# A change to a kernel

A Trainium2 kernel in Tile for eight cores. Each change is traced through the code before it is run; then its result is given, and at the end why.

## The inputs

From the reference program:

~~~python
kernel_name = 'mk_seq_postln_d2_jaxref_r8_84590e'
~~~

The reference program's inputs, by name, type and shape, before any split over the cores:

~~~text
L0_attn_x: bfloat16 [4, 1024, 128]
L0_attn_wq: bfloat16 [128, 1024]
L0_attn_wk_down: bfloat16 [128, 64]
L0_attn_wv_down: bfloat16 [128, 64]
L0_attn_wk_up: bfloat16 [32, 128]
L0_attn_wv_up: bfloat16 [32, 128]
L0_attn_wo: bfloat16 [1024, 128]
L0_ffn_rhs: bfloat16 [128, 128]
L1_attn_W_KQV: bfloat16 [384, 128]
L1_attn_W_O: bfloat16 [128, 128]
L1_ffn_W1: bfloat16 [512, 128]
L1_ffn_b1: bfloat16 [512]
L1_ffn_W2: bfloat16 [128, 512]
L1_ffn_b2: bfloat16 [128]
~~~

## The kernel

This version passes the check below. Parts that the changes do not touch are left out, as marked.

~~~python
import numpy as np
import concourse.bass as bass
import concourse.tile as tile
from concourse import mybir
from concourse.libnrt import (
    TRN2_NUM_CORES_PER_NODE,
    PhysicalAddress,
    get_dma_mask_from_physical,
    logical_to_physical_core_id,
)
BF = mybir.dt.bfloat16
F32 = mybir.dt.float32
ACTF = mybir.ActivationFunctionType
ALU = mybir.AluOpType
AX = mybir.AxisListType
ENG = mybir.EngineType
NODE = TRN2_NUM_CORES_PER_NODE
EPS = 1e-5
MAGIC = 12582912.0
GROUPS = [list(range(8))]
def input_shard_spec():
    return {}
def _phys_of(node_parity):
    return [logical_to_physical_core_id(lg, node_parity, trn_type="TRN2") for lg in range(NODE)]
def _bits(mask):
    return [e for e in range(16) if mask >> e & 1]
def _tables():
# ... lines 28 to 33 left out
    mask[0] = np.concatenate([np.tile(own, (1, 2)), np.tile(strict, (1, 2))], axis=0)
    mask[1] = np.concatenate([np.tile(own, (1, 2)), np.tile(own, (1, 2))], axis=0)
# ... lines 36 to 39 left out
    fr = np.tile(fr, (16, 1))
# ... lines 41 to 43 left out
    for p in range(128):
        qsel[p, (p // 8) % 4] = 1.0
    bsel = np.repeat(np.eye(4, dtype=np.float32)[:, :, None], 128, axis=2).astype(bf)
    return bsel, mask.astype(bf), cs.astype(bf), qsel.astype(bf)
LAT = {
    ("PE", "DVE"): 200, ("PE", "ACT"): 200, ("PE", "POOL"): 200, ("DVE", "PE"): 178, ("ACT", "PE"): 176, ("POOL", "PE"): 170,
    ("ACT", "DVE"): 155, ("DVE", "ACT"): 170, ("DVE", "DVE"): 127, ("POOL", "DVE"): 75, ("DVE", "POOL"): 155,
    ("POOL", "POOL"): 100, ("PE", "PE"): 0, ("ACT", "ACT"): 0, ("POOL", "ACT"): 100, ("ACT", "POOL"): 155,
}
class Op:
    def __init__(self, eng, dur, fn, deps, acq, rel, ready, bias):
        self.eng, self.dur, self.fn, self.acq, self.rel, self.ready, self.bias = eng, dur, fn, acq, rel, ready, bias
        self.deps = [d if isinstance(d, tuple) else (d, None) for d in deps if d is not None]
        self.users = []
        self.rank = None
class Hold:
    def __init__(self, kind):
        self.kind, self.slot, self.left = kind, None, 0
class Planner:
    def __init__(self, slots):
        self.ops = []
        self.slots = {k: list(range(n)) for k, n in slots.items()}
    def op(self, eng, dur, fn, *deps, acq=None, rel=None, ready=0, bias=0):
        o = Op(eng, dur, fn, deps, acq, rel, ready, bias)
        if rel is not None:
            rel.left += 1
        for d, _ in o.deps:
            d.users.append(o)
        self.ops.append(o)
        return o
    def lat(self, d, o, extra):
        return LAT[(d.eng, o.eng)] if extra is None else extra
    def run(self):
        for o in reversed(self.ops):
            best = 0
            for u in o.users:
                for d, e in u.deps:
                    if d is o:
                        best = max(best, u.rank + self.lat(o, u, e))
            o.rank = best + o.dur + o.bias
        free = {}
        waiting = {}
        for o in self.ops:
            waiting.setdefault(o.eng, []).append(o)
            free[o.eng] = 0
        for o in self.ops:
            o.end = None
        t, left = 0, len(self.ops)
        releases = []
        while left:
            progressed = False
            nxt = []
            for r in list(releases):
                if r[0] <= t:
                    r[1].left -= 1
                    if r[1].left == 0:
                        self.slots[r[1].kind].append(r[1].slot)
                        self.slots[r[1].kind].sort()
                    releases.remove(r)
                else:
                    nxt.append(r[0])
            for eng, lst in waiting.items():
                if free[eng] > t:
                    nxt.append(free[eng])
                    continue
                cand = []
                for o in lst:
                    if any(d.end is None for d, _ in o.deps):
                        continue
                    rt = max([o.ready] + [d.end + self.lat(d, o, e) for d, e in o.deps])
                    if rt > t:
                        nxt.append(rt)
                        continue
                    if o.acq is not None and not self.slots[o.acq.kind]:
                        continue
                    cand.append(o)
                if cand:
                    o = max(cand, key=lambda c: c.rank)
                    lst.remove(o)
                    if o.acq is not None:
                        o.acq.slot = self.slots[o.acq.kind].pop(0)
                    o.fn()
                    o.start, o.end = t, t + o.dur
                    free[eng] = o.end
                    if o.rel is not None:
                        releases.append((o.end + 180, o.rel))
                        nxt.append(o.end + 180)
                    nxt.append(o.end)
                    left -= 1
                    progressed = True
            if not progressed:
                t = min(n for n in nxt if n > t)
def kernel(tc: tile.TileContext, ins: dict, outs: list) -> None:
# ... lines 137 to 143 left out
    ins = {k: v[tuple(slice(None) for _ in v.shape)] for k, v in ins.items()}
    pools = []
    def pool(**kw):
        g = tc.tile_pool(**kw)
        pools.append(g)
        return g.__enter__()
    K = pool(name="konst", bufs=1)
    W = pool(name="work", bufs=4)
    PP = pool(name="probs", bufs=6)
    PS = pool(name="psum", bufs=1, space=bass.MemoryType.PSUM)
    s_tiles = [PS.tile([128, 2, 512], F32, tag=f"S{i}", name=f"S{i}") for i in range(3)]
    acc_t = PS.tile([128, 512], F32, tag="acc", name="acc")
    mt_t = PS.tile([128, 512], F32, tag="mt", name="mt")
    V, A, G, T = nc.vector, nc.scalar, nc.gpsimd, nc.tensor
    def as_bf(ap):
        return ap.bitcast(BF)
    def acopy(dst, src):
        A.activation(dst, src, ACTF.Copy)
    def mm(o, l, r, start=True, stop=True, skip=False):
        T.matmul(o, lhsT=l, rhs=r, start=start, stop=stop, skip_group_check=skip)
    pid_s = nc.sync.partition_id()
    par_s, bat_s = pid_s % 2, pid_s // 2
    pid_a = nc.scalar.partition_id()
    par_a, bat_a = pid_a % 2, pid_a // 2
    x = ins["L0_attn_x"]
    xk = K.tile([128, 8, 128], BF, name="xk")
    xv = x.rearrange("b (kb r two) d -> b two r kb d", two=2, r=64)
    ident = K.tile([128, 128], BF, name="ident")
    wq = K.tile([128, 1024], BF, name="wq")
    wku = K.tile([32, 128], BF, name="wku")
    wvu = K.tile([32, 128], BF, name="wvu")
    wkd = K.tile([128, 64], BF, name="wkd")
    wvd = K.tile([128, 64], BF, name="wvd")
    xres = K.tile([128, 4, 128], BF, name="xres")
    wo = K.tile([128, 8, 128], BF, name="wo")
    rhs = K.tile([128, 128], BF, name="rhs")
    wkqv = K.tile([128, 3, 128], BF, name="wkqv")
    wo1 = K.tile([128, 128], BF, name="wo1")
    w1 = K.tile([128, 4, 128], BF, name="w1")
    w2 = K.tile([128, 512], BF, name="w2")
    b1r = K.tile([4, 128], BF, name="b1r")
    bsel = K.tile([4, 4, 128], BF, name="bsel")
    b2 = K.tile([1, 128], BF, name="b2")
    maskt = K.tile([128, 128], BF, name="maskt")
    csT = K.tile([128, 2, 2, 4, 128], BF, name="csT")
    qself = K.tile([128, 4], BF, name="qself")
    A.dma_start(out=wq[:], in_=ins["L0_attn_wq"][:, :])
    nc.sync.dma_start(out=xk[0:64, 0:2], in_=xv[bass.ds(bat_s, 1), bass.ds(par_s, 1), :, 0:2, :])
    A.dma_start(out=xk[64:128, 0:2], in_=xv[bass.ds(bat_a, 1), bass.ds(1 - par_a, 1), :, 0:2, :])
    nc.sync.dma_start(out=xk[0:64, 2:8], in_=xv[bass.ds(bat_s, 1), bass.ds(par_s, 1), :, 2:8, :])
    A.dma_start(out=xk[64:128, 2:8], in_=xv[bass.ds(bat_a, 1), bass.ds(1 - par_a, 1), :, 2:8, :])
    G.memset(ident[:], 1.0)
    G.affine_select(
        out=ident[:], in_=ident[:], pattern=[[1, 128]], compare_op=ALU.is_equal, fill=0.0, base=0, channel_multiplier=-1
    )
    G.dma_start(out=wku[:], in_=ins["L0_attn_wk_up"][:, :])
    G.dma_start(out=wkd[:], in_=ins["L0_attn_wk_down"][:, :])
    G.dma_start(out=wvd[:], in_=ins["L0_attn_wv_down"][:, :])
    nc.sync.dma_start(out=maskt[:], in_=t_mask[bass.ds(par_s, 1), :, :])
    nc.sync.dma_start(out=wvu[:], in_=ins["L0_attn_wv_up"][:, :])
    nc.sync.dma_start(out=rhs[:], in_=ins["L0_ffn_rhs"][:, :])
    nc.sync.dma_start(out=wo[:], in_=ins["L0_attn_wo"].rearrange("(h k) d -> k h d", h=8))
    xrv = x.rearrange("b (c r two) d -> b two r c d", two=2, r=128)
    nc.sync.dma_start(out=xres[:], in_=xrv[bass.ds(bat_s, 1), bass.ds(par_s, 1), :, :, :])
    nc.sync.dma_start(out=wkqv[:], in_=ins["L1_attn_W_KQV"].rearrange("(k e) d -> e k d", k=3))
    nc.sync.dma_start(out=wo1[:], in_=ins["L1_attn_W_O"][:, :])
    nc.sync.dma_start(out=qself[:], in_=t_qsel[:, :])
    for half, dyn in ((0, par_s), (1, 1 - par_s)):
        nc.sync.dma_start(out=csT[:, half], in_=t_cs[bass.ds(dyn, 1), :, :, :, :])
    nc.sync.dma_start(out=w1[:], in_=ins["L1_ffn_W1"].rearrange("(b f) e -> f b e", b=4))
    nc.sync.dma_start(out=w2[:], in_=ins["L1_ffn_W2"][:, :])
    nc.sync.dma_start(out=b1r[:], in_=ins["L1_ffn_b1"].rearrange("(b f) -> b f", b=4))
    nc.sync.dma_start(out=b2[:], in_=ins["L1_ffn_b2"].unsqueeze(0))
    nc.sync.dma_start(out=bsel[:], in_=t_bsel[:, :, :])
    pd = [K.tile([128, 2, 2, 256], BF, name=f"pd{i}") for i in range(4)]
    v0 = K.tile([128, 8, 2, 33], BF, name="v0")
    v1 = K.tile([128, 8, 16, 9], BF, name="v1")
    neghalf = K.tile([128, 1], F32, name="neghalf")
    ones_f = K.tile([128, 128], F32, name="ones_f")
    ones_b = K.tile([1, 128], BF, name="ones_b")
    x2T = K.tile([128, 4, 2, 128], BF, name="x2T")
    every = K.tile([128, 4, 8, 128], BF, name="every")
    for t in pd:
        G.memset(t[:, :, :, 0:64], 0.0)
    G.memset(v0[:, :, :, 32:33], 1.0)
    G.memset(neghalf[:], -0.5)
    G.memset(ones_f[:], 1.0)
    G.memset(ones_b[:], 1.0)
    G.memset(v1[:, :, :, 8:9], 1.0)
    G.memset(every[:], 0.0)
    P = Planner({"S": 3, "mt": 1})
    op = P.op
    def S(h):
        return s_tiles[h.slot]
    xT = K.tile([128, 8, 2, 64], BF, name="xT")
    wkuT = K.tile([128, 32], BF, name="wkuT")
    wqT = K.tile([128, 8, 128], BF, name="wqT")
    wqk = K.tile([128, 4, 2, 2, 32], BF, name="wqk")
    wkd4 = K.tile([128, 2, 2, 32], BF, name="wkd4")
    for dup in range(2):
        op("POOL", 150, lambda dup=dup: G.tensor_copy(wkd4[:, :, dup, :], wkd[:].rearrange("p (g l) -> p g l", g=2)), ready=4300)
    wkd_op = P.ops[-1]
    hq = Hold("S")
    def f():
        for h in range(8):
            T.transpose(as_bf(S(hq)[:, h // 4, 128 * (h % 4) // 2 : 128 * (h % 4) // 2 + 64]), wq[:, h * 128 : (h + 1) * 128], ident[:])
    o_wqT = op("PE", 856, f, acq=hq, ready=3200)
    hk = Hold("mt")
    o_kuT = op("PE", 107, lambda: T.transpose(as_bf(mt_t[:, 0:16]), wku[:], ident[0:32, 0:32]), acq=hk, ready=3300)
    c_kuT = op("DVE", 85, lambda: V.tensor_copy(wkuT[:], as_bf(mt_t[:, 0:16])), o_kuT, rel=hk)
    c_wq0 = op("DVE", 331, lambda: V.tensor_copy(wqT[:, 0:4].rearrange("p a b -> p (a b)"), as_bf(S(hq)[:, 0, 0:256])), o_wqT, rel=hq)
    c_wq1 = op("ACT", 478, lambda: acopy(wqT[:, 4:8].rearrange("p a b -> p (a b)"), as_bf(S(hq)[:, 1, 0:256])), o_wqT, rel=hq)
    hx0 = Hold("S")
    def f():
        for i in range(2):
            T.transpose(as_bf(S(hx0)[:, 0, 64 * i : 64 * i + 64]), xk[:, i, :], ident[:])
    o_x0 = op("PE", 214, f, acq=hx0, ready=3800)
    c_x0 = op("DVE", 198, lambda: V.tensor_copy(xT[:, 0:2].rearrange("p a h r -> p (a h r)"), as_bf(S(hx0)[:, 0, 0:128])), o_x0, rel=hx0)
    hqk = Hold("S")
    def f():
        for h in range(8):
            mm(S(hqk)[:, 0, 32 * h : 32 * h + 32], wqT[:, h, :], wkuT[:])
    o_qk = op("PE", 216, f, c_wq0, c_wq1, c_kuT, acq=hqk)
    def qk_src():
        return S(hqk)[:, 0, 0:256].rearrange("p (g j l) -> p j g l", g=2, l=32)
    c_qk0 = op("DVE", 331, lambda: V.tensor_copy(wqk[:, :, :, 0, :], qk_src()), o_qk, rel=hqk)
    c_qk1 = op("ACT", 264, lambda: acopy(wqk[:, :, :, 1, :], qk_src()), o_qk, rel=hqk)
    hx1 = Hold("S")
    def f():
        for i in range(6):
            T.transpose(as_bf(S(hx1)[:, 0, 64 * i : 64 * i + 64]), xk[:, 2 + i, :], ident[:])
    o_x1 = op("PE", 642, f, acq=hx1, ready=4700)
    c_x1 = [
        op("ACT", 372, lambda: acopy(xT[:, 2:5].rearrange("p a h r -> p (a h r)"), as_bf(S(hx1)[:, 0, 0:192])), o_x1, rel=hx1),
        op("DVE", 460, lambda: V.tensor_copy(xT[:, 5:8].rearrange("p a h r -> p (a h r)"), as_bf(S(hx1)[:, 0, 192:384])), o_x1, rel=hx1),
    ]
    k0 = K.tile([128, 1024], BF, name="k0")
    q0 = K.tile([128, 4, 4, 128], BF, name="q0")
    K0, Q0, V0 = [None] * 4, [None] * 4, [None] * 4
    def proj0(c):
        xdep = [c_x0] if c == 0 else ([c_x1[0]] if c == 1 else c_x1)
        h1, h2 = Hold("mt" if c == 0 else "S"), Hold("S")
        on_act = c <= 1
        def b1_():
            return mt_t if c == 0 else S(h1)[:, 0, :]
        def f():
            t = b1_()
            mm(t[:, 0:256], wkd4[:].rearrange("p g u l -> p (g u l)"), xT[:, 2 * c : 2 * c + 2].rearrange("p a h r -> p (a h r)"))
            for i in range(2):
                mm(t[:, 256 + 64 * i : 320 + 64 * i], xT[:, 2 * c + i].rearrange("p h r -> p (h r)"), wvd[:])
        o = op("PE", 320, f, *xdep, wkd_op, acq=h1, ready=5100)
        e = "ACT" if on_act else "DVE"
        cp = acopy if on_act else V.tensor_copy
        K0[c] = op(e, 264 if on_act else 331, lambda: cp(k0[:, c * 256 : (c + 1) * 256], b1_()[:, 0:256]), o, rel=h1)
        V0[c] = op(
            e, 158 if on_act else 198,
            lambda: cp(v0[:, 2 * c : 2 * c + 2, :, 0:32], b1_()[:, 256:384].rearrange("p (a g l) -> p a g l", a=2, g=2)),
            o, rel=h1,
        )
        def f():
            for j in range(4):
                mm(
                    S(h2)[:, j // 2, 128 * (j % 2) : 128 * (j % 2) + 128],
                    wqk[:, j].rearrange("p g u l -> p (g u l)"),
                    xT[:, 2 * c : 2 * c + 2, 0, :],
                )
        o = op("PE", 428, f, *xdep, c_qk0, c_qk1, acq=h2)
        def qcp(cp, j2):
            return lambda: cp(q0[:, c, 2 * j2 : 2 * j2 + 2].rearrange("p j r -> p (j r)"), S(h2)[:, j2, 0:256])
        Q0[c] = [
            op("DVE", 331, qcp(V.tensor_copy, 0), o, rel=h2),
            op("ACT", 264, qcp(acopy, 1), o, rel=h2) if on_act else op("DVE", 331, qcp(V.tensor_copy, 1), o, rel=h2),
        ]
    for c in range(4):
        proj0(c)
    wvo = K.tile([128, 2, 128], BF, name="wvo")
    rhsq = K.tile([128, 128], BF, name="rhsq")
    rsc_b = K.tile([128, 128], F32, name="rsc_b")
    wvuT = K.tile([128, 32], BF, name="wvuT")
    rT = K.tile([128, 128], BF, name="rT")
    def vop(dur, fn, *deps, **kw):
        return op("DVE", dur, fn, *deps, **kw)
    def quantize_ops(src, dep, n, wd):
        am = W.tile([128, 1], F32, tag="am" + n, name="am")
        sc = W.tile([128, 1], F32, tag="sc" + n, name="sc")
        ri = W.tile([128, 1], F32, tag="ri" + n, name="ri")
        y = W.tile([128, 128], F32, tag="qy" + n, name="qy")
        q = W.tile([128, 128], BF, tag="qq" + n, name="qq")
        o = vop(202, lambda: V.tensor_reduce(am[:], src, axis=AX.X, op=ALU.max, apply_absolute_value=True), dep)
        o = osc = vop(69, lambda: V.tensor_scalar(sc[:], am[:], 1e-12, 1.0 / 127.0, op0=ALU.max, op1=ALU.mult), o)
        o = vop(75, lambda: V.reciprocal(ri[:], sc[:]), o)
        o = vop(196, lambda: V.tensor_scalar(y[:], src, ri[:, 0:1], MAGIC, op0=ALU.mult, op1=ALU.add), o)
        o = vop(135, lambda: V.tensor_scalar(y[:], y[:], MAGIC + 127.0, MAGIC - 127.0, op0=ALU.min, op1=ALU.max), o)
        o = vop(135, lambda: V.tensor_scalar(q[:], y[:], MAGIC, None, op0=ALU.subtract), o)
        return o, osc, sc, q
    hA = Hold("S")
    def f():
        T.transpose(as_bf(S(hA)[:, 0, 0:16]), wvu[:], ident[0:32, 0:32])
        T.transpose(as_bf(S(hA)[:, 0, 64:128]), rhs[:], ident[:])
    o = op("PE", 134, f, acq=hA, ready=6300)
    c_vu = vop(81, lambda: V.tensor_copy(wvuT[:], as_bf(S(hA)[:, 0, 0:16])), o, rel=hA)
    c_rT = vop(131, lambda: V.tensor_copy(rT[:], as_bf(S(hA)[:, 0, 64:128])), o, rel=hA)
    o_rq, o_rsc, rsc, rq = quantize_ops(rT[:], c_rT, "r", 0)
    dg = K.tile([128, 128], F32, name="dg")
    o_dg = op("POOL", 400, lambda: G.tensor_scalar(dg[:], ident[:], rsc[:, 0:1], None, op0=ALU.mult), o_rsc)
    hB = Hold("S")
    def f():
        for g in range(2):
            for h in range(4):
                mm(S(hB)[32 * h : 32 * h + 32, 0, 128 * g : 128 * g + 128], wvuT[:], wo[:, 4 * g + h, :], skip=True)
    o = op("PE", 323, f, c_vu, acq=hB, ready=7500)
    c_wvo = vop(331, lambda: V.tensor_copy(wvo[:].rearrange("p g d -> p (g d)"), S(hB)[:, 0, 0:256]), o, rel=hB)
    hC = Hold("S")
    def f():
        T.transpose(as_bf(S(hC)[:, 0, 0:64]), rq[:], ident[:])
        mm(S(hC)[:, 0, 128:256], ones_f[:], dg[:])
    o = op("PE", 533, f, o_rq, o_dg, acq=hC)
    c_rq = vop(131, lambda: V.tensor_copy(rhsq[:], as_bf(S(hC)[:, 0, 0:64])), o, rel=hC)
    c_rsc = vop(198, lambda: V.tensor_copy(rsc_b[:], S(hC)[:, 0, 128:256]), o, rel=hC)
    wT1 = K.tile([128, 5, 128], BF, name="wT1")
    wo1T = K.tile([128, 128], BF, name="wo1T")
    hD = Hold("S")
    def f():
        for i in range(4):
            T.transpose(as_bf(S(hD)[:, 0, 64 * i : 64 * i + 64]), wkqv[:, i, :] if i < 3 else wo1[:], ident[:])
    o = op("PE", 428, f, acq=hD, ready=8800)
    c_wT = vop(
        463, lambda: V.tensor_copy(wT1[:, 0:5:2, :], as_bf(S(hD)[:, 0, 0:192]).rearrange("p (a b) -> p a b", b=128)), o, rel=hD
    )
    c_wo1 = vop(131, lambda: V.tensor_copy(wo1T[:], as_bf(S(hD)[:, 0, 192:256])), o, rel=hD)
    c_rot = None
    for i in range(2):
        d2 = wT1[:, 2 * i + 1, :].rearrange("p (a two) -> p a two", two=2)
        s2 = wT1[:, 2 * i, :].rearrange("p (a two) -> p a two", two=2)
        op("POOL", 332, lambda d2=d2, s2=s2: G.tensor_scalar(d2[:, :, 0], s2[:, :, 1], -1.0, None, op0=ALU.mult), c_wT)
        c_rot = op("POOL", 176, lambda d2=d2, s2=s2: G.tensor_copy(d2[:, :, 1], s2[:, :, 0]), c_wT, (c_rot, 0) if c_rot else None)
    w1T = K.tile([128, 4, 128], BF, name="w1T")
    w2T = K.tile([128, 4, 128], BF, name="w2T")
    c_ffw = {}
    def ternary(key, src, dst, rdy):
        n = key
        rs = K.tile([128, 1], F32, name="rs" + n)
        th = K.tile([128, 3], F32, name="th" + n)
        lo = K.tile([128, 512], BF, name="lo" + n)
        hi = K.tile([128, 512], BF, name="hi" + n)
        wt = K.tile([128, 512], BF, name="wt" + n)
        o = vop(602, lambda: V.tensor_reduce(rs[:], src, axis=AX.X, op=ALU.add, apply_absolute_value=True), ready=rdy)
        h = Hold("mt")
        o = op("PE", 60, lambda: mm(mt_t[:, 0:1], ones_f[:], rs[:]), o, acq=h)
        o = vop(69, lambda: V.tensor_scalar(th[:, 0:1], mt_t[:, 0:1], 1.0 / 65536.0, 1e-8, op0=ALU.mult, op1=ALU.max), o, rel=h)
        o1 = vop(69, lambda: V.tensor_scalar(th[:, 1:2], th[:, 0:1], -0.5, None, op0=ALU.mult), o)
        o2 = vop(69, lambda: V.tensor_scalar(th[:, 2:3], th[:, 0:1], 0.5, None, op0=ALU.mult), o)
        o1 = vop(263, lambda: V.tensor_scalar(lo[:], src, th[:, 1:2], None, op0=ALU.is_lt), o1)
        o2 = vop(263, lambda: V.tensor_scalar(hi[:], src, th[:, 2:3], None, op0=ALU.is_gt), o2)
        o = vop(335, lambda: V.tensor_tensor(wt[:], hi[:], lo[:], op=ALU.subtract), o1, o2)
        h = Hold("mt")
        def f():
            for i in range(4):
                T.transpose(as_bf(mt_t[:, 64 * i : 64 * i + 64]), wt[:, i * 128 : (i + 1) * 128], ident[:])
        o = op("PE", 428, f, o, acq=h)
        c_ffw[key] = vop(331, lambda: V.tensor_copy(dst[:].rearrange("p a b -> p (a b)"), as_bf(mt_t[:, 0:256])), o, rel=h)
    ternary("w1", w1[:].rearrange("p a b -> p (a b)"), w1T, 12000)
    ternary("w2", w2[:], w2T, 12000)
    def layernorm_ops(src, dst, dep, n, psum=False, rel=None):
        st = W.tile([128, 6], F32, tag="st" + n, name="st")
        mv = W.tile([128, 2], F32, tag="mv" + n, name="mv")
        rs = W.tile([128, 1], F32, tag="rs" + n, name="rs")
        o = vop(202, lambda: V.bn_stats(st[:], src()), dep)
        o = vop(75, lambda: V.bn_aggr(mv[:], st[:]), o)
        def f():
            G.tensor_scalar(rs[:], mv[:, 1:2], EPS, None, op0=ALU.add)
            G.tensor_tensor(rs[:], rs[:], neghalf[:], op=ALU.pow)
        o = op("POOL", 790, f, o)
        return vop(
            319 if psum else 196,
            lambda: V.tensor_scalar(dst, src(), mv[:, 0:1], rs[:, 0:1], op0=ALU.subtract, op1=ALU.mult),
            o, rel=rel,
        )
    def through_psum(pe_dur, pe_fn, deps, dve_dur, dve_fn, ready=0):
        h = Hold("mt")
        o = op("PE", pe_dur, pe_fn, *deps, acq=h, ready=ready)
        return vop(dve_dur, dve_fn, o, rel=h)
    k1 = K.tile([128, 8, 2, 64], BF, name="k1")
    q1 = K.tile([128, 4, 4, 128], BF, name="q1")
    x2 = [K.tile([128, 128], BF, name=f"x2_{c}") for c in range(4)]
    x3b = [K.tile([128, 128], BF, name=f"x3b_{c}") for c in range(4)]
    x3T = K.tile([128, 4, 128], BF, name="x3T")
    yo = [K.tile([128, 128], BF, name=f"yo{c}") for c in range(4)]
    K1, Q1, V1, X3T = [None] * 4, [None] * 4, [None] * 4, [None] * 4
    same = _phys_of(0) == _phys_of(1)
    n_arms = NODE if same else 4 * NODE
    def arm_target(arm, r):
        ph = _phys_of(arm.node_id_4 & 1)[arm.logical - arm.logical % 8 + r]
        pa = PhysicalAddress.from_phys(ph)
        return pa, get_dma_mask_from_physical(arm.pa.phys, ph)
    def xchg_x2(c):
        for arm in tc.SwitchCoreId([ENG.Pool], n=n_arms):
            pa, mask = arm_target(arm, (arm.logical % 8) ^ 1)
            eng = _bits(mask)[:16]
            cc.remote_dma(
                x2T[:, c, 1, :], x2T[:, c, 0, :], remote_sem=cc.sems[c], pid=pa.pnc, routing_id=pa.rid,
                dma_engine_mask=sum(1 << e for e in eng),
            )
            cc.wait_inc(cc.sems[c], len(eng), acquire=[x2T[:, c, 1, :]])
    def send_out(c):
        for arm in tc.SwitchCoreId([ENG.Pool], n=n_arms):
            rank = arm.logical % 8
            if rank == 0:
                G.tensor_copy(every[:, c, 0, :], yo[c][:])
                cc.wait_inc(cc.sems[4 + c], 7 * 2, acquire=[every[:, c, :, :]])
            else:
                pa, mask = arm_target(arm, 0)
                eng = _bits(mask)
                eng = [eng[(2 * rank) % len(eng)], eng[(2 * rank + 1) % len(eng)]]
                cc.remote_dma(
                    every[:, c, rank, :], yo[c][:], remote_sem=cc.sems[4 + c], pid=pa.pnc, routing_id=pa.rid,
                    dma_engine_mask=sum(1 << e for e in eng),
                )
        ov = out.rearrange("b (c r p) d -> c r b (p d)", c=4, p=2)
        nc.sync.dma_start(out=ov[c], in_=every[:, c].rearrange("q (b p) d -> q b (p d)", p=2))
    def tail0(c, on, dep):
        onf = on[:].rearrange("p h l -> p (h l)")
        oT = W.tile([128, 2, 128], BF, tag="oT", name="oT")
        r1 = W.tile([128, 128], F32, tag="r1", name="r1")
        x1 = W.tile([128, 128], F32, tag="x1", name="x1")
        qT = W.tile([128, 128], BF, tag="qT", name="qT")
        f0 = W.tile([128, 128], F32, tag="f0", name="f0")
        def f():
            for i in range(2):
                T.transpose(as_bf(mt_t[:, 64 * i : 64 * i + 64]), onf[:, i * 128 : (i + 1) * 128], ident[:])
        o = through_psum(214, f, [dep], 198, lambda: V.tensor_copy(oT[:].rearrange("p a b -> p (a b)"), as_bf(mt_t[:, 0:128])))
        def f():
            for i in range(2):
                mm(mt_t[:, 0:128], oT[:, i, :], wvo[:, i, :], start=i == 0, stop=i == 1)
        o = through_psum(214, f, [o, c_wvo], 202, lambda: V.tensor_tensor(r1[:], mt_t[:, 0:128], xres[:, c, :], op=ALU.add))
        ox1 = layernorm_ops(lambda: r1[:], x1[:], o, "a")
        o, _, sc, q = quantize_ops(x1[:], ox1, "l", 0)
# ... lines 481 to 495 left out
        qa = W.tile([128, 128], BF, tag="qa", name="qa")
        qb = W.tile([128, 128], BF, tag="qb", name="qb")
        qs_ = W.tile([128, 128], BF, tag="qs", name="qs")
        h = Hold("mt")
        def f():
            for i in range(2):
                mm(mt_t[:, i * 128 : (i + 1) * 128], wT1[:, 2 + i, :], x2T[:, c, 0, :])
# ... lines 503 to 518 left out
        ta = W.tile([128, 2, 128], BF, tag="ta", name="ta")
        tb = W.tile([128, 2, 128], BF, tag="tb", name="tb")
        hk = Hold("mt")
        def f():
            for i in range(2):
                mm(mt_t[:, i * 256 : (i + 1) * 256], wT1[:, i, :], x2T[:, c].rearrange("p h r -> p (h r)"))
# ... lines 525 to 537 left out
        def f():
            for i in range(2):
                for h_ in range(2):
                    mm(
                        mt_t[64 * h_ : 64 * h_ + 64, i * 128 : (i + 1) * 128],
                        x2T[:, c, h_, 64 * i : 64 * i + 64], wT1[:, 4, :], skip=True,
                    )
# ... lines 545 to 548 left out
    def tail1a(c, on, dep):
        aT = W.tile([128, 128], BF, tag="aT", name="aT")
        r3 = W.tile([128, 128], F32, tag="r3", name="r3")
# ... lines 552 to 560 left out
        X3T[c] = through_psum(
            107, lambda: T.transpose(as_bf(mt_t[:, 0:64]), x3b[c][:], ident[:]), [o],
            131, lambda: V.tensor_copy(x3T[:, c, :], as_bf(mt_t[:, 0:64])),
        )
    def tail1b(c, last_scores, last_exp):
        h = Hold("S")
        g = W.tile([128, 4, 128], BF, tag="g", name="g")
        def f():
            t = S(h)[:, 0, :]
            mm(t, b1r[:], bsel[:].rearrange("p b r -> p (b r)"), skip=True)
            for b in range(4):
                mm(t[:, 128 * b : 128 * b + 128], w1T[:, b, :], x3T[:, c, :], start=False, skip=True)
        o = op("PE", 855, f, X3T[c], c_ffw["w1"], (last_scores, 0), acq=h)
        o = op("ACT", 480 + (1283 if c == 0 else 0), lambda: A.activation(g[:].rearrange("p b r -> p (b r)"), S(h)[:, 0, :], ACTF.Gelu), o, last_exp)
        def f():
            t = S(h)[:, 1, 0:128]
            mm(t, ident[:], x3b[c][:], stop=False)
            mm(t, ones_b[:], b2[:], start=False, stop=False)
            for b in range(4):
                mm(t, g[:, b, :], w2T[:, b, :], start=False, stop=b == 3)
        o = op("PE", 642, f, o, c_ffw["w2"])
        o = layernorm_ops(lambda: S(h)[:, 1, 0:128], yo[c][:], o, "d", psum=True, rel=h)
        op("POOL", 400, lambda: send_out(c), o)
    pd_use, pf_use = [None] * 4, [None] * 6
    counts = {"pd": 0, "pf": 0}
    state = {"sc": None, "exp": None}
    def batch(layer, c, jobs, diag, acc):
        h = Hold("S")
        box = {}
        def f_sc():
            s = S(h)
            if diag:
                for kb, lo, hi, o0, o1 in ((2 * c + 1, 64, 128, 0, 64), (2 * c, 0, 128, 64, 192)):
                    for i, (kT, heads, q, vs) in enumerate(jobs):
                        mm(s[:, i, 0:384].rearrange("p (u w) -> p u w", u=2)[:, :, o0:o1], kT(kb), q[:, :, lo:hi])
            else:
                for i, (kT, heads, q, vs, kb) in enumerate(jobs):
                    mm(s[:, i, :].rearrange("p (u w) -> p u w", u=4), kT(kb), q)
        kdeps = (K0 if layer == 0 else K1)[: c + 1]
        qdeps = (Q0 if layer == 0 else Q1)[c]
        vdeps = (V0 if layer == 0 else V1)[: c + 1]
        o_sc = op("PE", 520, f_sc, *kdeps, *qdeps, (state["sc"], 0) if state["sc"] else None, acq=h)
        state["sc"] = o_sc
        scale = 128.0**-0.5 if layer == 0 else 8.0**-0.5
        if diag:
            n = counts["pd"]
            counts["pd"] += 1
            p = pd[n % 4]
            prev = pd_use[n % 4]
            def f_exp():
                A.activation(p[:, :, :, 64:256], S(h)[:, :, 0:384].rearrange("p i (u w) -> p i u w", u=2), ACTF.Exp, scale=scale)
# ... lines 612 to 614 left out
        else:
            n = counts["pf"]
            counts["pf"] += 1
            p = PP.tile([128, 2, 4, 128], BF, tag="pf", name="pf")
            prev = pf_use[n % 6]
            def f_exp():
                A.activation(p[:].rearrange("p i u w -> p i (u w)"), S(h)[:], ACTF.Exp, scale=scale)
# ... lines 622 to 644 left out
    for layer in range(2):
        nh, l = ((8, 33), (16, 9))[layer]
        for c in range(4):
# ... lines 648 to 678 left out
            rec = W.tile([128, nh, 1], F32, tag=f"rec{layer}", name="rec")
            on = W.tile([128, nh, l - 1], BF, tag=f"on{layer}", name="on")
# ... lines 681 to 685 left out
                ),
                o,
            )
            (tail0, tail1a)[layer](c, on, prev_norm)
    for c in range(4):
        tail1b(c, state["sc"], state["exp"])
    with tc.collective(replica_groups=GROUPS, sems=8, shared_outs=[x2T[:, :, 1, :], every[:]]) as cc:
        with tc.manual_schedule(engines={ENG.PE, ENG.Activation, ENG.DVE, ENG.Pool}):
            P.run()
    for g in reversed(pools):
        g.__exit__(None, None, None)
~~~

## The check

Each version is built for the chip and then run in the instruction-level simulator with its race detector on. The run must end, and the outputs must be finite and agree with the reference within bounds. A version can fail by a data race, a semaphore race, a deadlock, NaN or inf, wrong values, a read of memory that it has not written, or a refusal by the build. The simulator fills memory that was never written with NaN and refuses most reads of bytes that still belong to an earlier tile. Tile gives a tile its slot at its first write; tiles of one tag take their slots in the order in which the code first writes them, while other ready work may be reordered; a deadlock over slots is found when the kernel is built. The race detector takes semaphore waits and drains, with what follows from them, as order. Queue order serves between TensorE's matmuls and transposes, except in the row-tile case below; on another engine it does not order a compute instruction's write after an earlier compute instruction's read, whatever the distance. It also counts as data races, when nothing orders them, two engines on one PSUM bank and 32-partition quadrant, reads included; two matmuls from different row tiles of one tiling mode into one bank and quadrant; and two Pool instructions in which different Q7 cores both read or both write the same 16 partitions, the cores being counted from each operand's start partition. A wait on an engine's compute instruction covers its earlier compute instructions. Most reads of SBUF or PSUM bytes last written under another tensor's name are refused, padding included.

## Change 1, to the kernel above

~~~diff
--- before.py
+++ after.py
@@ -45,6 +45,9 @@
         qsel[p, (p // 8) % 4] = 1.0
     bsel = np.repeat(np.eye(4, dtype=np.float32)[:, :, None], 128, axis=2).astype(bf)
     return bsel, mask.astype(bf), cs.astype(bf), qsel.astype(bf)
+def P_DESC(o):
+    fs = o.fn.__code__.co_freevars
+    return {n: c.cell_contents for n, c in zip(fs, o.fn.__closure__ or []) if n in ("c","layer","diag")}
 LAT = {
     ("PE", "DVE"): 200, ("PE", "ACT"): 200, ("PE", "POOL"): 200, ("DVE", "PE"): 178, ("ACT", "PE"): 176, ("POOL", "PE"): 170,
     ("ACT", "DVE"): 155, ("DVE", "ACT"): 170, ("DVE", "DVE"): 127, ("POOL", "DVE"): 75, ("DVE", "POOL"): 155,
@@ -53,6 +56,10 @@
 class Op:
     def __init__(self, eng, dur, fn, deps, acq, rel, ready, bias):
         self.eng, self.dur, self.fn, self.acq, self.rel, self.ready, self.bias = eng, dur, fn, acq, rel, ready, bias
+        self.alts = None
+        if isinstance(eng, dict):
+            self.alts, self.eng = eng, next(iter(eng))
+            self.dur = eng[self.eng]
         self.deps = [d if isinstance(d, tuple) else (d, None) for d in deps if d is not None]
         self.users = []
         self.rank = None
@@ -62,9 +69,10 @@
 class Planner:
     def __init__(self, slots):
         self.ops = []
+        self.bias = 0
         self.slots = {k: list(range(n)) for k, n in slots.items()}
-    def op(self, eng, dur, fn, *deps, acq=None, rel=None, ready=0, bias=0):
-        o = Op(eng, dur, fn, deps, acq, rel, ready, bias)
+    def op(self, eng, dur, fn, *deps, acq=None, rel=None, ready=0):
+        o = Op(eng, dur, fn, deps, acq, rel, ready, self.bias)
         if rel is not None:
             rel.left += 1
         for d, _ in o.deps:
@@ -80,12 +88,12 @@
                 for d, e in u.deps:
                     if d is o:
                         best = max(best, u.rank + self.lat(o, u, e))
-            o.rank = best + o.dur + o.bias
+            o.rank = best + o.dur
         free = {}
         waiting = {}
-        for o in self.ops:
-            waiting.setdefault(o.eng, []).append(o)
-            free[o.eng] = 0
+        for eng in ("PE", "DVE", "POOL", "ACT"):
+            waiting[eng] = [o for o in self.ops if eng == o.eng or (o.alts and eng in o.alts)]
+            free[eng] = 0
         for o in self.ops:
             o.end = None
         t, left = 0, len(self.ops)
@@ -118,11 +126,15 @@
                         continue
                     cand.append(o)
                 if cand:
-                    o = max(cand, key=lambda c: c.rank)
-                    lst.remove(o)
+                    o = max(cand, key=lambda c: c.rank + c.bias)
+                    for l in waiting.values():
+                        if o in l:
+                            l.remove(o)
+                    if o.alts:
+                        o.eng, o.dur = eng, o.alts[eng]
                     if o.acq is not None:
                         o.acq.slot = self.slots[o.acq.kind].pop(0)
-                    o.fn()
+                    o.fn(eng) if o.alts else o.fn()
                     o.start, o.end = t, t + o.dur
                     free[eng] = o.end
                     if o.rel is not None:
@@ -163,8 +175,6 @@
         T.matmul(o, lhsT=l, rhs=r, start=start, stop=stop, skip_group_check=skip)
     pid_s = nc.sync.partition_id()
     par_s, bat_s = pid_s % 2, pid_s // 2
-    pid_a = nc.scalar.partition_id()
-    par_a, bat_a = pid_a % 2, pid_a // 2
     x = ins["L0_attn_x"]
     xk = K.tile([128, 8, 128], BF, name="xk")
     xv = x.rearrange("b (kb r two) d -> b two r kb d", two=2, r=64)
@@ -187,11 +197,18 @@
     maskt = K.tile([128, 128], BF, name="maskt")
     csT = K.tile([128, 2, 2, 4, 128], BF, name="csT")
     qself = K.tile([128, 4], BF, name="qself")
+    warm = K.tile([1, 2], F32, name="warm")
+    V.memset(warm[:], 0.0)
     A.dma_start(out=wq[:], in_=ins["L0_attn_wq"][:, :])
+    A.activation(warm[:, 0:1], warm[:, 1:2], ACTF.Exp)
+    A.dma_start(out=wvu[:], in_=ins["L0_attn_wv_up"][:, :])
+    A.dma_start(out=rhs[:], in_=ins["L0_ffn_rhs"][:, :])
+    A.dma_start(out=wo[:], in_=ins["L0_attn_wo"].rearrange("(h k) d -> k h d", h=8))
+    A.dma_start(out=wkqv[:], in_=ins["L1_attn_W_KQV"].rearrange("(k e) d -> e k d", k=3))
     nc.sync.dma_start(out=xk[0:64, 0:2], in_=xv[bass.ds(bat_s, 1), bass.ds(par_s, 1), :, 0:2, :])
-    A.dma_start(out=xk[64:128, 0:2], in_=xv[bass.ds(bat_a, 1), bass.ds(1 - par_a, 1), :, 0:2, :])
+    nc.sync.dma_start(out=xk[64:128, 0:2], in_=xv[bass.ds(bat_s, 1), bass.ds(1 - par_s, 1), :, 0:2, :])
     nc.sync.dma_start(out=xk[0:64, 2:8], in_=xv[bass.ds(bat_s, 1), bass.ds(par_s, 1), :, 2:8, :])
-    A.dma_start(out=xk[64:128, 2:8], in_=xv[bass.ds(bat_a, 1), bass.ds(1 - par_a, 1), :, 2:8, :])
+    nc.sync.dma_start(out=xk[64:128, 2:8], in_=xv[bass.ds(bat_s, 1), bass.ds(1 - par_s, 1), :, 2:8, :])
     G.memset(ident[:], 1.0)
     G.affine_select(
         out=ident[:], in_=ident[:], pattern=[[1, 128]], compare_op=ALU.is_equal, fill=0.0, base=0, channel_multiplier=-1
@@ -200,12 +217,8 @@
     G.dma_start(out=wkd[:], in_=ins["L0_attn_wk_down"][:, :])
     G.dma_start(out=wvd[:], in_=ins["L0_attn_wv_down"][:, :])
     nc.sync.dma_start(out=maskt[:], in_=t_mask[bass.ds(par_s, 1), :, :])
-    nc.sync.dma_start(out=wvu[:], in_=ins["L0_attn_wv_up"][:, :])
-    nc.sync.dma_start(out=rhs[:], in_=ins["L0_ffn_rhs"][:, :])
-    nc.sync.dma_start(out=wo[:], in_=ins["L0_attn_wo"].rearrange("(h k) d -> k h d", h=8))
     xrv = x.rearrange("b (c r two) d -> b two r c d", two=2, r=128)
     nc.sync.dma_start(out=xres[:], in_=xrv[bass.ds(bat_s, 1), bass.ds(par_s, 1), :, :, :])
-    nc.sync.dma_start(out=wkqv[:], in_=ins["L1_attn_W_KQV"].rearrange("(k e) d -> e k d", k=3))
     nc.sync.dma_start(out=wo1[:], in_=ins["L1_attn_W_O"][:, :])
     nc.sync.dma_start(out=qself[:], in_=t_qsel[:, :])
     for half, dyn in ((0, par_s), (1, 1 - par_s)):
@@ -222,7 +235,7 @@
     ones_f = K.tile([128, 128], F32, name="ones_f")
     ones_b = K.tile([1, 128], BF, name="ones_b")
     x2T = K.tile([128, 4, 2, 128], BF, name="x2T")
-    every = K.tile([128, 4, 8, 128], BF, name="every")
+    every = [K.tile([128, 8, 128], BF, name=f"every{c}") for c in range(4)]
     for t in pd:
         G.memset(t[:, :, :, 0:64], 0.0)
     G.memset(v0[:, :, :, 32:33], 1.0)
@@ -230,9 +243,16 @@
     G.memset(ones_f[:], 1.0)
     G.memset(ones_b[:], 1.0)
     G.memset(v1[:, :, :, 8:9], 1.0)
-    G.memset(every[:], 0.0)
     P = Planner({"S": 3, "mt": 1})
     op = P.op
+    for i in range(4):
+        for j in range(2):
+            op("POOL", 435, lambda i=i, j=j: G.memset(every[i][:, 4 * j : 4 * j + 4], 0.0), ready=4600)
+    def copy_op(n, dst, src, *deps, alts=("DVE", "ACT"), **kw):
+        durs = {"DVE": 65 + n, "ACT": 52 + 0.833 * n}
+        def f(eng):
+            (V.tensor_copy if eng == "DVE" else acopy)(dst() if callable(dst) else dst, src())
+        return op({e: int(durs[e]) for e in alts}, 0, f, *deps, **kw)
     def S(h):
         return s_tiles[h.slot]
     xT = K.tile([128, 8, 2, 64], BF, name="xT")
@@ -241,13 +261,13 @@
     wqk = K.tile([128, 4, 2, 2, 32], BF, name="wqk")
     wkd4 = K.tile([128, 2, 2, 32], BF, name="wkd4")
     for dup in range(2):
-        op("POOL", 150, lambda dup=dup: G.tensor_copy(wkd4[:, :, dup, :], wkd[:].rearrange("p (g l) -> p g l", g=2)), ready=4300)
+        op("DVE", 85, lambda dup=dup: V.tensor_copy(wkd4[:, :, dup, :], wkd[:].rearrange("p (g l) -> p g l", g=2)), ready=3900)
     wkd_op = P.ops[-1]
     hq = Hold("S")
     def f():
         for h in range(8):
             T.transpose(as_bf(S(hq)[:, h // 4, 128 * (h % 4) // 2 : 128 * (h % 4) // 2 + 64]), wq[:, h * 128 : (h + 1) * 128], ident[:])
-    o_wqT = op("PE", 856, f, acq=hq, ready=3200)
+    o_wqT = op("PE", 856, f, acq=hq, ready=3150)
     hk = Hold("mt")
     o_kuT = op("PE", 107, lambda: T.transpose(as_bf(mt_t[:, 0:16]), wku[:], ident[0:32, 0:32]), acq=hk, ready=3300)
     c_kuT = op("DVE", 85, lambda: V.tensor_copy(wkuT[:], as_bf(mt_t[:, 0:16])), o_kuT, rel=hk)
@@ -257,33 +277,36 @@
     def f():
         for i in range(2):
             T.transpose(as_bf(S(hx0)[:, 0, 64 * i : 64 * i + 64]), xk[:, i, :], ident[:])
-    o_x0 = op("PE", 214, f, acq=hx0, ready=3800)
+    o_x0 = op("PE", 214, f, acq=hx0, ready=4400)
     c_x0 = op("DVE", 198, lambda: V.tensor_copy(xT[:, 0:2].rearrange("p a h r -> p (a h r)"), as_bf(S(hx0)[:, 0, 0:128])), o_x0, rel=hx0)
     hqk = Hold("S")
     def f():
         for h in range(8):
-            mm(S(hqk)[:, 0, 32 * h : 32 * h + 32], wqT[:, h, :], wkuT[:])
-    o_qk = op("PE", 216, f, c_wq0, c_wq1, c_kuT, acq=hqk)
-    def qk_src():
-        return S(hqk)[:, 0, 0:256].rearrange("p (g j l) -> p j g l", g=2, l=32)
-    c_qk0 = op("DVE", 331, lambda: V.tensor_copy(wqk[:, :, :, 0, :], qk_src()), o_qk, rel=hqk)
-    c_qk1 = op("ACT", 264, lambda: acopy(wqk[:, :, :, 1, :], qk_src()), o_qk, rel=hqk)
+            for i in range(2):
+                mm(S(hqk)[:, i, 32 * h : 32 * h + 32], wqT[:, h, :], wkuT[:])
+    o_qk = op("PE", 432, f, c_wq0, c_wq1, c_kuT, acq=hqk)
+    def qk_src(i):
+        return S(hqk)[:, i, 0:256].rearrange("p (g j l) -> p j g l", g=2, l=32)
+    c_qk0 = op("DVE", 331, lambda: V.tensor_copy(wqk[:, :, :, 0, :], qk_src(0)), o_qk, rel=hqk)
+    c_qk1 = op("ACT", 264, lambda: acopy(wqk[:, :, :, 1, :], qk_src(1)), o_qk, rel=hqk)
     hx1 = Hold("S")
     def f():
         for i in range(6):
             T.transpose(as_bf(S(hx1)[:, 0, 64 * i : 64 * i + 64]), xk[:, 2 + i, :], ident[:])
-    o_x1 = op("PE", 642, f, acq=hx1, ready=4700)
+    o_x1 = op("PE", 642, f, acq=hx1, ready=6000)
     c_x1 = [
-        op("ACT", 372, lambda: acopy(xT[:, 2:5].rearrange("p a h r -> p (a h r)"), as_bf(S(hx1)[:, 0, 0:192])), o_x1, rel=hx1),
-        op("DVE", 460, lambda: V.tensor_copy(xT[:, 5:8].rearrange("p a h r -> p (a h r)"), as_bf(S(hx1)[:, 0, 192:384])), o_x1, rel=hx1),
+        copy_op(
+            128, xT[:, 2 * c : 2 * c + 2].rearrange("p a h r -> p (a h r)"),
+            lambda c=c: as_bf(S(hx1)[:, 0, 128 * (c - 1) : 128 * c]), o_x1, rel=hx1,
+        )
+        for c in range(1, 4)
     ]
     k0 = K.tile([128, 1024], BF, name="k0")
     q0 = K.tile([128, 4, 4, 128], BF, name="q0")
     K0, Q0, V0 = [None] * 4, [None] * 4, [None] * 4
     def proj0(c):
-        xdep = [c_x0] if c == 0 else ([c_x1[0]] if c == 1 else c_x1)
+        xdep = [c_x0] if c == 0 else [c_x1[c - 1]]
         h1, h2 = Hold("mt" if c == 0 else "S"), Hold("S")
-        on_act = c <= 1
         def b1_():
             return mt_t if c == 0 else S(h1)[:, 0, :]
         def f():
@@ -291,14 +314,10 @@
             mm(t[:, 0:256], wkd4[:].rearrange("p g u l -> p (g u l)"), xT[:, 2 * c : 2 * c + 2].rearrange("p a h r -> p (a h r)"))
             for i in range(2):
                 mm(t[:, 256 + 64 * i : 320 + 64 * i], xT[:, 2 * c + i].rearrange("p h r -> p (h r)"), wvd[:])
-        o = op("PE", 320, f, *xdep, wkd_op, acq=h1, ready=5100)
-        e = "ACT" if on_act else "DVE"
-        cp = acopy if on_act else V.tensor_copy
-        K0[c] = op(e, 264 if on_act else 331, lambda: cp(k0[:, c * 256 : (c + 1) * 256], b1_()[:, 0:256]), o, rel=h1)
-        V0[c] = op(
-            e, 158 if on_act else 198,
-            lambda: cp(v0[:, 2 * c : 2 * c + 2, :, 0:32], b1_()[:, 256:384].rearrange("p (a g l) -> p a g l", a=2, g=2)),
-            o, rel=h1,
+        o = op("PE", 320, f, *xdep, wkd_op, acq=h1, ready=4500)
+        K0[c] = copy_op(256, k0[:, c * 256 : (c + 1) * 256], lambda: b1_()[:, 0:256], o, rel=h1)
+        V0[c] = copy_op(
+            128, v0[:, 2 * c : 2 * c + 2, :, 0:32], lambda: b1_()[:, 256:384].rearrange("p (a g l) -> p a g l", a=2, g=2), o, rel=h1
         )
         def f():
             for j in range(4):
@@ -308,11 +327,11 @@
                     xT[:, 2 * c : 2 * c + 2, 0, :],
                 )
         o = op("PE", 428, f, *xdep, c_qk0, c_qk1, acq=h2)
-        def qcp(cp, j2):
-            return lambda: cp(q0[:, c, 2 * j2 : 2 * j2 + 2].rearrange("p j r -> p (j r)"), S(h2)[:, j2, 0:256])
         Q0[c] = [
-            op("DVE", 331, qcp(V.tensor_copy, 0), o, rel=h2),
-            op("ACT", 264, qcp(acopy, 1), o, rel=h2) if on_act else op("DVE", 331, qcp(V.tensor_copy, 1), o, rel=h2),
+            copy_op(
+                256, q0[:, c, 2 * j2 : 2 * j2 + 2].rearrange("p j r -> p (j r)"), lambda j2=j2: S(h2)[:, j2, 0:256], o, rel=h2
+            )
+            for j2 in range(2)
         ]
     for c in range(4):
         proj0(c)
@@ -340,9 +359,9 @@
     def f():
         T.transpose(as_bf(S(hA)[:, 0, 0:16]), wvu[:], ident[0:32, 0:32])
         T.transpose(as_bf(S(hA)[:, 0, 64:128]), rhs[:], ident[:])
-    o = op("PE", 134, f, acq=hA, ready=6300)
-    c_vu = vop(81, lambda: V.tensor_copy(wvuT[:], as_bf(S(hA)[:, 0, 0:16])), o, rel=hA)
-    c_rT = vop(131, lambda: V.tensor_copy(rT[:], as_bf(S(hA)[:, 0, 64:128])), o, rel=hA)
+    o = op("PE", 134, f, acq=hA, ready=5000)
+    c_vu = copy_op(32, wvuT[:], lambda: as_bf(S(hA)[:, 0, 0:16]), o, rel=hA)
+    c_rT = copy_op(128, rT[:], lambda: as_bf(S(hA)[:, 0, 64:128]), o, rel=hA)
     o_rq, o_rsc, rsc, rq = quantize_ops(rT[:], c_rT, "r", 0)
     dg = K.tile([128, 128], F32, name="dg")
     o_dg = op("POOL", 400, lambda: G.tensor_scalar(dg[:], ident[:], rsc[:, 0:1], None, op0=ALU.mult), o_rsc)
@@ -351,26 +370,26 @@
         for g in range(2):
             for h in range(4):
                 mm(S(hB)[32 * h : 32 * h + 32, 0, 128 * g : 128 * g + 128], wvuT[:], wo[:, 4 * g + h, :], skip=True)
-    o = op("PE", 323, f, c_vu, acq=hB, ready=7500)
-    c_wvo = vop(331, lambda: V.tensor_copy(wvo[:].rearrange("p g d -> p (g d)"), S(hB)[:, 0, 0:256]), o, rel=hB)
+    o = op("PE", 323, f, c_vu, acq=hB, ready=6600)
+    c_wvo = copy_op(256, wvo[:].rearrange("p g d -> p (g d)"), lambda: S(hB)[:, 0, 0:256], o, rel=hB)
     hC = Hold("S")
     def f():
         T.transpose(as_bf(S(hC)[:, 0, 0:64]), rq[:], ident[:])
         mm(S(hC)[:, 0, 128:256], ones_f[:], dg[:])
     o = op("PE", 533, f, o_rq, o_dg, acq=hC)
-    c_rq = vop(131, lambda: V.tensor_copy(rhsq[:], as_bf(S(hC)[:, 0, 0:64])), o, rel=hC)
-    c_rsc = vop(198, lambda: V.tensor_copy(rsc_b[:], S(hC)[:, 0, 128:256]), o, rel=hC)
+    c_rq = copy_op(128, rhsq[:], lambda: as_bf(S(hC)[:, 0, 0:64]), o, rel=hC)
+    c_rsc = copy_op(128, rsc_b[:], lambda: S(hC)[:, 0, 128:256], o, rel=hC)
     wT1 = K.tile([128, 5, 128], BF, name="wT1")
     wo1T = K.tile([128, 128], BF, name="wo1T")
     hD = Hold("S")
     def f():
         for i in range(4):
             T.transpose(as_bf(S(hD)[:, 0, 64 * i : 64 * i + 64]), wkqv[:, i, :] if i < 3 else wo1[:], ident[:])
-    o = op("PE", 428, f, acq=hD, ready=8800)
-    c_wT = vop(
-        463, lambda: V.tensor_copy(wT1[:, 0:5:2, :], as_bf(S(hD)[:, 0, 0:192]).rearrange("p (a b) -> p a b", b=128)), o, rel=hD
+    o = op("PE", 428, f, acq=hD, ready=9000)
+    c_wT = copy_op(
+        384, wT1[:, 0:5:2, :], lambda: as_bf(S(hD)[:, 0, 0:192]).rearrange("p (a b) -> p a b", b=128), o, rel=hD
     )
-    c_wo1 = vop(131, lambda: V.tensor_copy(wo1T[:], as_bf(S(hD)[:, 0, 192:256])), o, rel=hD)
+    c_wo1 = copy_op(128, wo1T[:], lambda: as_bf(S(hD)[:, 0, 192:256]), o, rel=hD)
     c_rot = None
     for i in range(2):
         d2 = wT1[:, 2 * i + 1, :].rearrange("p (a two) -> p a two", two=2)
@@ -402,8 +421,10 @@
                 T.transpose(as_bf(mt_t[:, 64 * i : 64 * i + 64]), wt[:, i * 128 : (i + 1) * 128], ident[:])
         o = op("PE", 428, f, o, acq=h)
         c_ffw[key] = vop(331, lambda: V.tensor_copy(dst[:].rearrange("p a b -> p (a b)"), as_bf(mt_t[:, 0:256])), o, rel=h)
+    P.bias = 20000
     ternary("w1", w1[:].rearrange("p a b -> p (a b)"), w1T, 12000)
     ternary("w2", w2[:], w2T, 12000)
+    P.bias = 0
     def layernorm_ops(src, dst, dep, n, psum=False, rel=None):
         st = W.tile([128, 6], F32, tag="st" + n, name="st")
         mv = W.tile([128, 2], F32, tag="mv" + n, name="mv")
@@ -449,18 +470,18 @@
         for arm in tc.SwitchCoreId([ENG.Pool], n=n_arms):
             rank = arm.logical % 8
             if rank == 0:
-                G.tensor_copy(every[:, c, 0, :], yo[c][:])
-                cc.wait_inc(cc.sems[4 + c], 7 * 2, acquire=[every[:, c, :, :]])
+                G.tensor_copy(every[c][:, 0, :], yo[c][:])
+                cc.wait_inc(cc.sems[4 + c], 7 * 2, acquire=[every[c][:]])
             else:
                 pa, mask = arm_target(arm, 0)
                 eng = _bits(mask)
                 eng = [eng[(2 * rank) % len(eng)], eng[(2 * rank + 1) % len(eng)]]
                 cc.remote_dma(
-                    every[:, c, rank, :], yo[c][:], remote_sem=cc.sems[4 + c], pid=pa.pnc, routing_id=pa.rid,
+                    every[c][:, rank, :], yo[c][:], remote_sem=cc.sems[4 + c], pid=pa.pnc, routing_id=pa.rid,
                     dma_engine_mask=sum(1 << e for e in eng),
                 )
         ov = out.rearrange("b (c r p) d -> c r b (p d)", c=4, p=2)
-        nc.sync.dma_start(out=ov[c], in_=every[:, c].rearrange("q (b p) d -> q b (p d)", p=2))
+        nc.sync.dma_start(out=ov[c], in_=every[c][:].rearrange("q (b p) d -> q b (p d)", p=2))
     def tail0(c, on, dep):
         onf = on[:].rearrange("p h l -> p (h l)")
         oT = W.tile([128, 2, 128], BF, tag="oT", name="oT")
@@ -566,21 +587,26 @@
         h = Hold("S")
         g = W.tile([128, 4, 128], BF, tag="g", name="g")
         def f():
-            t = S(h)[:, 0, :]
-            mm(t, b1r[:], bsel[:].rearrange("p b r -> p (b r)"), skip=True)
+            mm(S(h)[:, 0, :], b1r[:], bsel[:].rearrange("p b r -> p (b r)"), skip=True)
+        o = op("PE", 427, f, c_ffw["w1"], (last_scores, 0), (X3T[c], -600), acq=h)
+        def f():
             for b in range(4):
-                mm(t[:, 128 * b : 128 * b + 128], w1T[:, b, :], x3T[:, c, :], start=False, skip=True)
-        o = op("PE", 855, f, X3T[c], c_ffw["w1"], (last_scores, 0), acq=h)
-        o = op("ACT", 480 + (1283 if c == 0 else 0), lambda: A.activation(g[:].rearrange("p b r -> p (b r)"), S(h)[:, 0, :], ACTF.Gelu), o, last_exp)
-        def f():
-            t = S(h)[:, 1, 0:128]
-            mm(t, ident[:], x3b[c][:], stop=False)
-            mm(t, ones_b[:], b2[:], start=False, stop=False)
+                mm(S(h)[:, 0, 128 * b : 128 * b + 128], w1T[:, b, :], x3T[:, c, :], start=False, skip=True)
+        o = op("PE", 428, f, X3T[c], o)
+        t_ = lambda: S(h)[:, 1, 0:128]
+        def f():
+            mm(t_(), ident[:], x3b[c][:], stop=False)
+            mm(t_(), ones_b[:], b2[:], start=False, stop=False)
+        o2 = op("PE", 214, f, o)
+        o = op(
+            "ACT", 480 + (1283 if c == 0 else 0),
+            lambda: A.activation(g[:].rearrange("p b r -> p (b r)"), S(h)[:, 0, :], ACTF.Gelu), o, last_exp,
+        )
+        def f():
             for b in range(4):
-                mm(t, g[:, b, :], w2T[:, b, :], start=False, stop=b == 3)
-        o = op("PE", 642, f, o, c_ffw["w2"])
-        o = layernorm_ops(lambda: S(h)[:, 1, 0:128], yo[c][:], o, "d", psum=True, rel=h)
-        op("POOL", 400, lambda: send_out(c), o)
+                mm(t_(), g[:, b, :], w2T[:, b, :], start=False, stop=b == 3)
+        o = op("PE", 428, f, o, o2, c_ffw["w2"])
+        return layernorm_ops(t_, yo[c][:], o, "d", psum=True, rel=h)
     pd_use, pf_use = [None] * 4, [None] * 6
     counts = {"pd": 0, "pf": 0}
     state = {"sc": None, "exp": None}
@@ -599,7 +625,7 @@
         kdeps = (K0 if layer == 0 else K1)[: c + 1]
         qdeps = (Q0 if layer == 0 else Q1)[c]
         vdeps = (V0 if layer == 0 else V1)[: c + 1]
-        o_sc = op("PE", 520, f_sc, *kdeps, *qdeps, (state["sc"], 0) if state["sc"] else None, acq=h)
+        o_sc = op("PE", 450, f_sc, *kdeps, *qdeps, (state["sc"], 0) if state["sc"] else None, acq=h)
         state["sc"] = o_sc
         scale = 128.0**-0.5 if layer == 0 else 8.0**-0.5
         if diag:
@@ -686,10 +712,16 @@
                 ),
                 o,
             )
+            P.bias = 20000 if layer == 1 and c < 3 else 0
             (tail0, tail1a)[layer](c, on, prev_norm)
+            P.bias = 0
+    outs_ = []
     for c in range(4):
-        tail1b(c, state["sc"], state["exp"])
-    with tc.collective(replica_groups=GROUPS, sems=8, shared_outs=[x2T[:, :, 1, :], every[:]]) as cc:
+        P.bias = -3000 if c < 3 else 0
+        outs_.append(tail1b(c, state["sc"], state["exp"]))
+    for c in range(4):
+        op("POOL", 400, lambda c=c: send_out(c), outs_[c])
+    with tc.collective(replica_groups=GROUPS, sems=8, shared_outs=[x2T[:, :, 1, :]] + [e[:] for e in every]) as cc:
         with tc.manual_schedule(engines={ENG.PE, ENG.Activation, ENG.DVE, ENG.Pool}):
             P.run()
     for g in reversed(pools):
~~~

### Trace

1. Hunks in order.
 - `P_DESC`: unused helper.
 - `Op.alts`, `self.bias`, four fixed engine lists, selection by `c.rank + c.bias`: host-side planning only.
 - `pid_a` removed; all four `xk` loads go to `nc.sync`.
 - New `warm` tile [1,2], memset by DVE, read by an ACT Exp; `wvu`, `rhs`, `wo`, `wkqv` loads move to the ACT queue.
 - `every` becomes four tiles [128,8,128]; its memset becomes eight planned Pool ops, run inside `tc.collective`.
 - `copy_op`: DVE or ACT copy. `wkd4` copies move from Pool to DVE.
 - `hqk` products are written to both banks of the slot; `c_x1` becomes three copies.
 - `proj0`, hA, hB, hC and hD copies become `copy_op`.
 - `ternary` bias; `send_out` indices; `tail1b` split into five PE/ACT ops; `send_out` ops planned after all `tail1b`; new `shared_outs` list.

2. Planner: can an op with two engines run twice? It sits in `waiting["DVE"]` and `waiting["ACT"]`. On choice, `for l in waiting.values(): if o in l: l.remove(o)` takes it out of both, and `left` falls by one. `o.fn(eng)` passes the real engine name, and `f(eng)` accepts it. The latency keys that new producers can form, such as ACT to POOL after `c_wT` or DVE to PE after `wkd_op`, are in `LAT`. The `bias=` keyword is gone; no printed call passes it.

3. Late binding in the new lambdas. `c_x1` uses `lambda c=c`, `Q0` uses `lambda j2=j2`, and the memset uses `i=i, j=j`. `hA` to `hD`, `hx1` and `hqk` are each assigned once, so callbacks see the right hold. In `tail1b`, every `f` is handed to `op` before the next `def f`, and `t_`, `g`, `h`, `c` are local to that call. `send_out` binds `c=c`. Each callback reaches its intended slot.

4. `c_x1` indices. Transposes i=0..5 write fp32 columns 64i to 64i+64 of bank 0. Copy c=1 reads columns 0:128, which hold i=0,1, the blocks `xk` 2 and 3, into `xT[:,2:4]`. Copy c=2 reads 128:256 into `xT[:,4:6]`; c=3 reads 256:384 into `xT[:,6:8]`. Each is 256 bf16 on both sides. `proj0(c)` waits on `c_x1[c - 1]`, the copy that fills exactly `xT[:,2c:2c+2]`. Shapes and dependencies agree.

5. Do DVE and ACT now collide on a bank? K0 and V0 of one `h1` may land on different engines and read one bank, as may the `hx1`, hA, hC and hD copies. The Trainium skill's PSUM page says even two reads collide on one bank and quadrant. Tile orders any same-bank pair of two engines within one tensor, and every `S(h)` access names one of the `s_tiles`, so semaphores come with these copies. For `hqk` the two readers now have banks 0 and 1, each filled by its own eight products; `qk_src(0)` and `qk_src(1)` read equal values. PSUM reads in bf16 and fp32 are legal on both engines, and all outputs are in SBUF.

6. `warm`: `V.memset(warm[:], 0.0)` writes both columns before the Exp reads column 1 and writes column 0. Nothing else reads it. The moved loads keep their destinations and shapes, and `bass.ds(1 - par_s, 1)` is the half that `1 - par_a` selected. No cast or transpose is introduced.

7. `tail1b`, slot held by `h`. First op: bias product starts bank 0, all 512 columns, `start=True`. Second: four products, `start=False`, columns 0:128 to 384:512. Then `o2` opens bank 1 columns 0:128 with `ident` x `x3b[c]` and adds `b2`; Gelu reads bank 0; the last four products accumulate into bank 1 with the final stop at b=3. Could another `first_mm` clear bank 1 midway? The hold is released only by the normalisation (`rel=h`), and bank 0's start clears bank 0 only. Bank 1 is opened once, so the sums survive. `(X3T[c], -600)` still demands `d.end` set, so X3T is emitted earlier, and the true reader of `x3T` follows it.

8. Slot deadlock? Four `tail1b` want three S slots. Each acquires once, after `last_scores`, and its remaining ops need no further S; `c_ffw["w2"]` needs only `mt`, whose holders release on their own. The fourth proceeds after a release. The `g` and `std` tags have four uses on four buffers. The inner ops of `batch` and `f_pv` are partly left out, but this change gives them no new hold.

9. `send_out` order: rank 0 blocks Pool on `cc.sems[4 + c]` for 14. Seven senders on two engines each supply 7*2 = 14. Senders have finished the pair exchange and need nothing from rank 0 afterwards. `P.bias` is 0 for these ops. No cycle.

10. The memset of `every`. Before, it preceded `with tc.collective`; now `G.memset(every[i][:, 4 * j : 4 * j + 4], 0.0)` is issued in `P.run()` inside it. Trips (0,0), (1,1), (3,1) cover rows 0:4, 4:8, 4:8; together all eight rows of each tile. Local readers: rank 0's copy and the sync DMA on every core. The memsets are ready at 4600 with Pool nearly idle, far ahead of any normalised output, and Tile tracks these overlaps.

11. Is rank 0's memset ordered before ranks 2 to 7 write into `every[c]`? The pair exchange links only r and r^1, so that order must come from the collective's ready handshake. Where the handshake is issued relative to the planned memsets is not printed, and the Trainium skill does not say. If it is sent on entry, this is a data race on bytes written by two cores; if it follows the memsets, it is ordered. In time the memsets precede the sends by most of the kernel, so values are not threatened.

12. Weighing: the arithmetic, shapes, banks and slots all close. The riskiest new access is the memset of `every` inside the collective; locally it closes through Tile's access tracking and `acquire=[every[c][:]]`, while the remote side rests on the handshake. No printed line makes a fault certain. The forecast is a pass, with a data race as the main alternative.

Verdict before the run: it passes the check (chance of passing: 62 in 100).

### Result

The version failed with a data race.

~~~text
concourse.bass_interp.WorkerRaceCondition: Worker process crashed during simulation: 1 (exit code 1)
Worker 1 raised bass_rust.RaceCondition: Multi-core race on every0_171: prior op issued by core 0, current op issued by core 3 (detected on core 0)
WRITE(every0_171) without proper synchronization with prior op WRITE(every0_171) which is core 0 Pool instruction #20, but this WRITE is only synchronized with core 0 Pool instructions through #4.
Prior Instruction I-424 :  PL Memset wait:S[DMAHOSTGEN0_88]>=16 out=[dt.bfloat16@every0_171_set:[[1024, 128], [1, 512]]] mode=Const constant=0  layer=timed_kernel
Current Instruction I-5693 :  PL RemoteDMAHostgenTriggerAnt wait:S[monotonic_255]>=R[Pool_monotonic_255_cnt] out=[dt.bfloat16@every0_171_set+384:[[1024, 128], [1, 128]]] in=[dt.bfloat16@yo0_227_set:[[128, 128], [1, 128]]] local_sem_update=SyncUpdate(sync_type='semaphore', id=130, ant_name='DMAHOSTGEN1_88', update_mode='sem-add-imm', update_value=2, update_reg=None) dma_engine_masks=[192] alu_ops=[0] n_srcs=[1] n_dsts=[1] dst_core_ids=[4] dst_routing_ids=[0] dst_write_sems=[105] dst_write_sem_names=['collective_4_88'] src_core_ids=[256] src_read_sems=[256] src_read_sem_names=['']  layer=timed_k [cut]
Prior Instruction Traceback:
File "kernel.py", line 726, in kernel
P.run()
File "kernel.py", line 137, in run
o.fn(eng) if o.alts else o.fn()
File "kernel.py", line 250, in <lambda>
op("POOL", 435, lambda i=i, j=j: G.memset(every[i][:, 4 * j : 4 * j + 4], 0.0), ready=4600)
Current Instruction Traceback:
File "kernel.py", line 726, in kernel
P.run()
File "kernel.py", line 137, in run
o.fn(eng) i
~~~

## Trying a fix

Step 11 found it: core 0's Pool #20 is the planned memset of `every[0]`; core 3's write at +384 is ordered only after core 0's Pool #4. Clearing all four tiles before `tc.collective` puts the memsets ahead of its readiness signal.

~~~diff
--- before.py
+++ after.py
@@ -246,7 +246,6 @@
     P = Planner({"S": 3, "mt": 1})
     op = P.op
-    for i in range(4):
-        for j in range(2):
-            op("POOL", 435, lambda i=i, j=j: G.memset(every[i][:, 4 * j : 4 * j + 4], 0.0), ready=4600)
+    for t in every:
+        G.memset(t[:], 0.0)
     def copy_op(n, dst, src, *deps, alts=("DVE", "ACT"), **kw):
         durs = {"DVE": 65 + n, "ACT": 52 + 0.833 * n}
~~~

Every byte of the four tiles is now cleared before the collective that names them in `shared_outs`, as the passing kernel did with its single tile, so peers' writes follow the clears. Tile sizes and planned holds are unchanged. The risk left is a fault elsewhere in the change that this race hid. Chance of passing: 87 in 100.

The patched version passed the check.

The run confirms that the clears, once outside the collective, are ordered before the peers' writes, and the check finds no second fault; the patched version was not run on a chip. The patch cures the fault. It gives up the planner's placement of these clears: the eight half-tile ops with `ready=4600` become four whole-tile memsets before `P.run()`. The four separate tiles and the rest of the change stay.

## Why change 1 failed

Deciding rule, from the message: a remote write must be synchronized with the owner's earlier write of the same bytes. Before the change, `G.memset(every[:], 0.0)` stood ahead of `with tc.collective`, so entering the collective ordered it before the peers' writes. The pair exchange joins 2 with 3 and adds no order with core 0.

Core 3 sends only after both layers and `tail1b`, while core 0's memset depends on no late value, so the zeros land first by a wide margin (not run). On a chip this does no harm in practice: only the checker objects.

The trace in hindsight. Step 11 asked the right question and then left it open: "If it is sent on entry, this is a data race". Its escape, "In time the memsets precede the sends by most of the kernel", answers whether values suffer, not what the race detector asks. Step 12 turned that into a pass. No printed wait or signal links core 0's planned memset to rank 3's `cc.remote_dma`, and the patched version supplies the order by moving the clears back out. The `acquire=[every[c][:]]` that step 12 names for the local side guards rank 0's later accesses and does not order an earlier memset before a peer's write.

Step 9 is false where it says "rank 0 blocks Pool on `cc.sems[4 + c]` for 14": as called here, `cc.wait_inc` declares the count and itself holds no engine. Its 7*2 = 14 is right. Step 10's "Tile tracks these overlaps" holds for one core only. Step 10 also counts rank 0's copy among the local readers, but `G.tensor_copy(every[c][:, 0, :], yo[c][:])` writes the tile; of the two it names, only the sync DMA reads it.

To carry over. When a change moves the initialisation of a buffer listed in `shared_outs` from before the collective to inside it, look for a signal that orders that write before every peer's remote write; a wide gap in time does not satisfy the race detector.
